# A change to a kernel

A Trainium2 kernel in Tile. Each change is traced through the code before it is run; then its result is given, and at the end why.

## The inputs

From the reference program:

~~~python
kernel_name = 'mk_hybrid_d1_jaxref_r4_5aaeb0'
~~~

The reference program's inputs, by name, type and shape:

~~~text
L0_attn_a_x: float32 [2, 2048, 256]
L0_attn_a_w_in: float32 [768, 256]
L0_attn_a_b_in: float32 [768]
L0_attn_a_w_out: float32 [256, 256]
L0_attn_a_b_out: float32 [256]
L0_attn_b_Wq: float32 [256, 256]
L0_attn_b_bq: float32 [256]
L0_attn_b_Wk: float32 [256, 256]
L0_attn_b_bk: float32 [256]
L0_attn_b_Wv: float32 [256, 256]
L0_attn_b_bv: float32 [256]
L0_attn_b_temperature: float32 [16, 1, 1]
L0_ffn_W_fc: float32 [1024, 256]
L0_ffn_W_proj: float32 [256, 1024]
~~~

## The kernel

This version passes the check below.

~~~python
from contextlib import ExitStack
import concourse.bass as bass
import concourse.tile as tile
from concourse import mybir
from concourse.masks import make_identity
from concourse._compat import with_exitstack
F32 = mybir.dt.float32
BF16 = mybir.dt.bfloat16
AF = mybir.ActivationFunctionType
ALU = mybir.AluOpType
AX = mybir.AxisListType
PSUM = bass.MemoryType.PSUM
DRAM = bass.MemoryType.DRAM
P = 128
NB = 2
T = 2048
D = 256
H = 16
DH = 16
F = 1024
GB = 4
EPS = 1e-5
GROUPS = [(0, 0, 4), (0, 4, 4), (0, 8, 4), (0, 12, 4), (1, 0, 4), (1, 4, 4), (1, 8, 4), (1, 12, 2), (1, 14, 2)]
PREP = [(b, t, 4) for b in range(NB) for t in range(0, T // P, 4)]
PR, PM, PO = 3, 1, 1
SB = 6
GAP = 2
RATIO = 0.55
RATES = (1.7, 3.8), (2.2, 4.8)
LOG = 1
AHEAD = 300
@with_exitstack
def hybrid_kernel(ctx: ExitStack, tc: tile.TileContext, x, wq, wk, wv, bq, bk, bv, wo, bo,
                  Wq, bq2, Wk, bk2, Wv, bv2, temp, wfc, wproj, out):
    nc = tc.nc
    V, S, G, PE = nc.vector, nc.scalar, nc.gpsimd, nc.tensor
    cp = ctx.enter_context(tc.tile_pool(name="const", bufs=1))
    sp = ctx.enter_context(tc.tile_pool(name="s", bufs=1))
    gp = ctx.enter_context(tc.tile_pool(name="g", bufs=1))
    dp = ctx.enter_context(tc.tile_pool(name="d", bufs=1, space=DRAM))
    pr = ctx.enter_context(tc.tile_pool(name="pr", bufs=PR, space=PSUM))
    pm = ctx.enter_context(tc.tile_pool(name="pm", bufs=PM, space=PSUM))
    po = ctx.enter_context(tc.tile_pool(name="po", bufs=PO, space=PSUM))
    ident = cp.tile([P, P], F32, name="ident")
    make_identity(nc, ident)
    mhalf = cp.tile([P, GB], F32, name="mhalf")
    G.memset(mhalf, -0.5)
    def add(out, a, b):
        G.tensor_tensor(out, a, b, ALU.add)
    def wload(w, n, name, eng=nc.sync):
        k = w.shape[0] // P
        t = cp.tile([P, k, n], F32, name=name)
        eng.dma_start(t, w.rearrange("(k p) n -> p k n", p=P))
        return t
    def colbias(b, name):
        t = cp.tile([P, 2], F32, name=name)
        nc.sync.dma_start(t, b.rearrange("(m p) -> p m", p=P))
        return t
    def rowbias(bs, name):
        t = cp.tile([P, len(bs) * D], F32, name=name)
        for i, b in enumerate(bs):
            nc.sync.dma_start(t[:, i * D:(i + 1) * D], b.partition_broadcast(P))
        return t
    xf = x.rearrange("b t d -> (b t) d")
    of = out.rearrange("b t d -> (b t) d")
    x0 = [sp.tile([P, 2, GB, D], F32, tag="s", bufs=SB, name=f"x0_{i}") for i in range(2)]
    for gl in range(4):
        (nc.sync, S)[gl % 2].dma_start(x0[gl // 2][:, gl % 2], xf[gl * 512:(gl + 1) * 512, :].rearrange(
            "(t p) d -> p t d", p=P))
    wk_s, wq_s = wload(wk, D, "wk_s"), wload(wq, D, "wq_s")
    bk_s, bq_s = colbias(bk, "bk_s"), colbias(bq, "bq_s")
    wv_s = wload(wv, D, "wv_s", S)
    bv_s = rowbias([bv], "bv_s")
    wo_s = wload(wo, D, "wo_s", S)
    bo_s = rowbias([bo], "bo_s")
    wfc_s = wload(wfc, F, "wfc_s", S)
    wproj_s = wload(wproj, D, "wproj_s", S)
    wkv_s = cp.tile([P, 2, 2 * D], F32, name="wkv_s")
    S.dma_start(wkv_s[:, :, 0:D], Wk.rearrange("(k p) n -> p k n", p=P))
    S.dma_start(wkv_s[:, :, D:2 * D], Wv.rearrange("(k p) n -> p k n", p=P))
    wq2_s = wload(Wq, D, "wq2_s", S)
    bkv_s = rowbias([bk2, bv2], "bkv_s")
    bq2_s = colbias(bq2, "bq2_s")
    ntemp = cp.tile([P, H], F32, name="ntemp")
    nc.sync.dma_start(ntemp, temp.rearrange("h a b -> (h a b)").partition_broadcast(P))
    G.tensor_scalar(ntemp, ntemp, -1.0, 1.0, ALU.mult, ALU.mult)
    qk_d = [dp.tile([2, H, 3, DH, T], BF16, name=f"qk_d{b}") for b in range(NB)]
    v_d = dp.tile([NB * T, D], F32, name="v_d")
    def norm(X, xh, nb, nm):
        st = gp.tile([P, GB, 6], F32, tag="st", bufs=2, name=f"st_{nm}")
        mv = gp.tile([P, GB, 2], F32, tag="mv", bufs=2, name=f"mv_{nm}")
        rs = gp.tile([P, 2, GB], F32, tag="rs", bufs=2, name=f"rs_{nm}")
        for t in range(nb):
            V.bn_stats(st[:, t, :], X[:, t, :])
        for t in range(nb):
            V.bn_aggr(mv[:, t, :], st[:, t, :])
        G.tensor_scalar(rs[:, 0, 0:nb], mv[:, 0:nb, 1], EPS, 1.0, ALU.add, ALU.mult)
        G.tensor_tensor(rs[:, 1, 0:nb], rs[:, 0, 0:nb], mhalf[:, 0:nb], ALU.pow)
        G.tensor_scalar(rs[:, 0, 0:nb], mv[:, 0:nb, 0], -1.0, 1.0, ALU.mult, ALU.mult)
        for t in range(nb):
            vec().tensor_scalar(xh[:, t, :], X[:, t, :], rs[:, 0, t:t + 1], rs[:, 1, t:t + 1], ALU.add, ALU.mult)
    def psum(nm):
        return pm.tile([P, 512], F32, tag="pm", name=f"ps_{nm}")
    def transposed(xh, xT, nb, nm):
        for c in range(2):
            ps = psum(f"t{nm}_{c}")
            for t in range(nb):
                PE.transpose(ps[:, t * P:(t + 1) * P], xh[:, t, c * P:(c + 1) * P], ident)
            S.copy(xT[:, c, 0:nb * P], ps[:, 0:nb * P])
            yield .11 * nb, 0
    def new_xT(nm):
        return gp.tile([P, 2, GB * P], F32, tag="xT", bufs=2, name=f"xT_{nm}")
    def split(src, nm, eng):
        parts = gp.tile([P, 3, 512], BF16, tag="parts", bufs=2, name=f"parts_{nm}")
        rem = gp.tile([P, 512], F32, tag="rem", bufs=1, name=f"rem_{nm}")
        eng.tensor_scalar(parts[:, 0, :], src, 1.0, 1.0, ALU.mult, ALU.mult)
        eng.tensor_tensor(rem, src, parts[:, 0, :], ALU.subtract)
        eng.tensor_scalar(parts[:, 1, :], rem, 1.0, 1.0, ALU.mult, ALU.mult)
        eng.tensor_tensor(parts[:, 2, :], rem, parts[:, 1, :], ALU.subtract)
        return parts
    def rows_of(dram, b, t0, nb):
        r = (b * T // P + t0) * P
        return dram[r:r + nb * P, :].rearrange("(t p) d -> p t d", p=P)
    def proj_qk(b, t0, i, m, xT, eng, pool=psum):
        w, bb = ((wk_s, bk_s), (wq_s, bq_s))[i]
        nm = f"qk{b}_{t0}_{m}_{i}"
        ps = pool(nm)
        for c in range(2):
            PE.matmul(ps[:, 0:512], w[:, c, m * P:(m + 1) * P], xT[:, c, :], start=(c == 0), stop=(c == 1))
        qf = gp.tile([P, 512], F32, tag="qf", bufs=2, name=f"qf_{nm}")
        S.activation(qf, ps[:, 0:512], AF.Identity, bias=bb[:, m:m + 1])
        parts = split(qf, nm, eng)
        for r in range(3):
            nc.sync.dma_start(qk_d[b][i, m * 8:(m + 1) * 8, r, :, t0 * P:t0 * P + 512], parts[:, r, :])
    def proj_v(b, t0, t2, xT):
        ps = psum(f"v{b}_{t0}_{t2}")
        for t in range(2):
            tt = t2 * 2 + t
            for c in range(2):
                PE.matmul(ps[:, t * D:(t + 1) * D], xT[:, c, tt * P:(tt + 1) * P], wv_s[:, c, :],
                          start=(c == 0), stop=(c == 1))
        vs = gp.tile([P, 2, D], F32, tag="qf", bufs=2, name=f"vs_{b}_{t0}_{t2}")
        S.copy(vs.rearrange("p t d -> p (t d)"), ps)
        for t in range(2):
            add(vs[:, t, :], vs[:, t, :], bv_s)
        nc.sync.dma_start(rows_of(v_d, b, t0 + 2 * t2, 2), vs)
    def prep_a(b, t0):
        nm = f"a{b}_{t0}"
        X = gp.tile([P, GB, D], F32, tag="xa", bufs=2, name=f"xa_{nm}")
        nc.sync.dma_start(X, rows_of(xf, b, t0, 4))
        norm(X, X, 4, nm)
        yield 0, 3.7
        xT = new_xT(nm)
        yield from transposed(X, xT, 4, nm)
        for i in range(2):
            for m in range(2):
                proj_qk(b, t0, i, m, xT, G)
                yield 1.7, 3.6
        for t2 in range(2):
            proj_v(b, t0, t2, xT)
            yield 1.7, 1.4
    def rest_a(xT0):
        for t0 in range(0, 16, 4):
            proj_qk(0, t0, 0, 1, xT0[:, t0 // 2:t0 // 2 + 2, :], G)
            yield 1.7, 3.6
        for t0 in range(0, 16, 4):
            for m in range(2):
                if (t0, m) != (0, 0):
                    proj_qk(0, t0, 1, m, xT0[:, t0 // 2:t0 // 2 + 2, :], G)
                    yield 1.7, 3.6
        for t0 in range(0, 16, 4):
            for t2 in range(2):
                proj_v(0, t0, t2, xT0[:, t0 // 2:t0 // 2 + 2, :])
                yield 1.7, 1.4
    def row(lhsT, rhs, scale, ma, nm):
        s_ = sp.tile([P, T], F32, tag="s", bufs=SB, name=f"s_{nm}")
        for hf in range(2):
            ps = pr.tile([P, 1024], F32, tag="pr", name=f"psr_{nm}_{hf}")
            for c in range(2):
                at[0] = PE.matmul(ps[:, c * 512:(c + 1) * 512], lhsT,
                                  rhs[:, hf * 1024 + c * 512:hf * 1024 + (c + 1) * 512], start=True, stop=True)
            V.tensor_scalar(s_[:, hf * 1024:(hf + 1) * 1024], ps, scale, None, ALU.mult, ALU.min,
                            accum_out=ma[:, hf:hf + 1])
        return s_
    def row_pair(rows, scale, nm):
        ma = sp.tile([P, 2, 2], F32, tag="ma", bufs=4, name=f"ma_{nm}")
        mn = sp.tile([P, 2], F32, tag="mn", bufs=4, name=f"mn_{nm}")
        s2 = [row(rows[r][0], rows[r][1], scale, ma[:, r, :], f"{nm}_{r}") for r in range(2)]
        V.tensor_tensor(mn, ma[:, :, 0], ma[:, :, 1], ALU.min)
        for r in range(2):
            S.activation(s2[r], s2[r], AF.Exp, bias=mn[:, r:r + 1], scale=-1.0, accum_out=rows[r][2])
        return s2
    def load_rep_inner(dst, src):
        nc.sync.dma_start(dst[0:48], src)
        nc.sync.dma_start(dst[48:96], src)
        nc.sync.dma_start(dst[96:128], src[0:32])
    def load_rep_outer(dst, src):
        for i, p in enumerate((0, 0, 0, 1, 1, 1, 2, 2)):
            nc.sync.dma_start(dst[i * 16:(i + 1) * 16], src[p * 16:(p + 1) * 16])
    def attn_a(g):
        b, t0, nb = GROUPS[g]
        R = gp.tile([P, GB, H], F32, tag="R", bufs=3, name=f"R_{g}")
        st[g] = R
        rows = []
        for h in range(H):
            kst = sp.tile([P, T], BF16, tag="stk", bufs=6, name=f"kst_{g}_{h}")
            load_rep_inner(kst, qk_d[b][0, h].rearrange("r d t -> (r d) t"))
            qst = sp.tile([P, 512], BF16, tag="qst", bufs=3, name=f"qst_{g}_{h}")
            load_rep_outer(qst[:, 0:nb * P],
                           qk_d[b][1, h].rearrange("r d t -> (r d) t")[:, t0 * P:(t0 + nb) * P])
            for t in range(nb):
                rows.append((qst[:, t * P:(t + 1) * P], kst, R[:, t, h:h + 1]))
                if len(rows) == 2:
                    row_pair(rows, -0.25, f"a{g}_{h}_{t}")
                    rows = []
                    yield
    def post_a(g):
        b, t0, nb = GROUPS[g]
        R = st[g]
        ri = gp.tile([P, GB, H], F32, tag="ri", bufs=2, name=f"ri_{g}")
        V.reciprocal(ri[:, 0:nb], R[:, 0:nb])
        vec().tensor_tensor(ri[:, 0:nb], ri[:, 0:nb], R[:, 0:nb], ALU.mult)
        o = gp.tile([P, GB, D], F32, tag="xa", bufs=2, name=f"o_{g}")
        nc.sync.dma_start(o[:, 0:nb], rows_of(v_d, b, t0, nb))
        xr = gp.tile([P, GB, D], F32, tag="xr", bufs=4, name=f"xr_{g}")
        st[g] = xr
        nc.sync.dma_start(xr[:, 0:nb], rows_of(xf, b, t0, nb))
        for t in range(nb):
            ov = o[:, t, :].rearrange("p (h d) -> p h d", d=DH)
            vec().tensor_tensor(ov, ov, ri[:, t, :].unsqueeze(2).to_broadcast([P, H, DH]), ALU.mult)
        yield 0, .7 * nb
        oT = new_xT(f"o{g}")
        yield from transposed(o, oT, nb, f"o{g}")
        for t2 in range(nb // 2):
            ps = psum(f"o{g}_{t2}")
            for t in range(2):
                tt = t2 * 2 + t
                for c in range(2):
                    PE.matmul(ps[:, t * D:(t + 1) * D], oT[:, c, tt * P:(tt + 1) * P], wo_s[:, c, :],
                              start=(c == 0), stop=(c == 1))
            os_ = gp.tile([P, 2, D], F32, tag="qf", bufs=2, name=f"os_{g}_{t2}")
            S.copy(os_.rearrange("p t d -> p (t d)"), ps)
            for t in range(2):
                add(os_[:, t, :], os_[:, t, :], bo_s)
            xv = xr[:, t2 * 2:t2 * 2 + 2, :]
            add(xv, xv, os_)
            yield 1.7, 2.5
    def ffn(g, k):
        nb = GROUPS[g][2]
        nm = f"{k}_{g}"
        w = nb * P
        xr = st[g]
        xh = gp.tile([P, GB, D], F32, tag="xh", bufs=1, name=f"xh_{nm}")
        norm(xr, xh, nb, f"f{nm}")
        yield 0, 1.5 + .54 * nb
        xT = new_xT(f"f{nm}")
        yield from transposed(xh, xT, nb, f"f{nm}")
        h = gp.tile([P, F // P, 512], F32, tag="h", bufs=1, name=f"h_{nm}")
        for f in range(F // P):
            ps = psum(f"h{nm}_{f}")
            for c in range(2):
                PE.matmul(ps[:, 0:w], wfc_s[:, c, f * P:(f + 1) * P], xT[:, c, 0:w], start=(c == 0), stop=(c == 1))
            rl = gp.tile([P, 512], F32, tag="rl", bufs=2, name=f"rl_{nm}_{f}")
            S.activation(rl[:, 0:w], ps[:, 0:w], AF.Relu)
            vec().tensor_tensor(h[:, f, 0:w], rl[:, 0:w], rl[:, 0:w], ALU.mult)
            yield .43 * nb, .31 * nb
        for t2 in range(nb // 2):
            ps = psum(f"y{nm}_{t2}")
            for t in range(2):
                tt = t2 * 2 + t
                for f in range(F // P):
                    PE.matmul(ps[:, t * D:(t + 1) * D], h[:, f, tt * P:(tt + 1) * P], wproj_s[:, f, :],
                              start=(f == 0), stop=(f == F // P - 1))
                    if f % 4 == 3 and (t, f) != (1, F // P - 1):
                        yield 1.7, 0, True
            y = gp.tile([P, 512], F32, tag="y", bufs=2, name=f"y_{nm}_{t2}")
            S.copy(y, ps)
            acc = gp.tile([P, 512], F32, tag="acc", bufs=1, name=f"acc_{nm}_{t2}")
            mem = gp.tile([P, 512], F32, tag="mem", bufs=1, name=f"mem_{nm}_{t2}")
            spk = gp.tile([P, 512], F32, tag="spk", bufs=1, name=f"spk_{nm}_{t2}")
            vec().tensor_scalar(acc, y, 1.0, None, ALU.is_gt)
            yield 1.7, 1.5
            for k in range(4):
                e = vec()
                e.tensor_scalar(mem, y if k == 0 else mem, 0.9, 1.0, ALU.mult, ALU.mult)
                e.tensor_tensor(mem, mem, y, ALU.add)
                e.tensor_tensor(mem, mem, acc if k == 0 else spk, ALU.subtract)
                e.tensor_scalar(spk, mem, 1.0, None, ALU.is_gt)
                e.tensor_tensor(acc, acc, spk, ALU.add)
                yield 0, 5.5
            vec().tensor_scalar(acc, acc, 0.2, 1.0, ALU.mult, ALU.mult)
            xv = xr[:, t2 * 2:t2 * 2 + 2, :].rearrange("p t d -> p (t d)")
            add(xv, xv, acc)
            yield 0, 1.7
    def prep_b(g):
        nb = GROUPS[g][2]
        xr = st[g]
        xh = gp.tile([P, GB, D], F32, tag="xh", bufs=1, name=f"xhb_{g}")
        norm(xr, xh, nb, f"b{g}")
        yield 0, 1.5 + .54 * nb
        xT = new_xT(f"b{g}")
        yield from transposed(xh, xT, nb, f"b{g}")
        qT = gp.tile([P, 2, 512], F32, tag="qT", bufs=2, name=f"qT_{g}")
        kv_d = []
        for t in range(nb):
            nm = f"b{g}_{t}"
            ps = psum(f"kv{nm}")
            for c in range(2):
                PE.matmul(ps, xT[:, c, t * P:(t + 1) * P], wkv_s[:, c, :], start=(c == 0), stop=(c == 1))
            kv = gp.tile([P, 512], F32, tag="qf", bufs=2, name=f"kv_{nm}")
            S.copy(kv, ps)
            add(kv, kv, bkv_s)
            parts = split(kv, nm, vec())
            kd = dp.tile([2, 3, P, D], BF16, tag="kvd", bufs=12, name=f"kvd_{nm}")
            for i in range(2):
                nc.sync.dma_start(kd[i].rearrange("r p d -> p r d"), parts[:, :, i * D:(i + 1) * D])
            kv_d.append(kd)
            yield 1.7, 4.7
        for m in range(2):
            ps = psum(f"q2{g}_{m}")
            for c in range(2):
                PE.matmul(ps[:, 0:nb * P], wq2_s[:, c, m * P:(m + 1) * P], xT[:, c, 0:nb * P],
                          start=(c == 0), stop=(c == 1))
            S.activation(qT[:, m, 0:nb * P], ps[:, 0:nb * P], AF.Identity, bias=bq2_s[:, m:m + 1])
            yield .43 * nb, 0
        sb[g] = kv_d, qT
    def attn_b(g):
        b, t0, nb = GROUPS[g]
        kv_d, qT = sb[g]
        xr = st[g]
        for t in range(nb):
            hd = t0 + t
            kst = sp.tile([P, T], BF16, tag="stk", bufs=6, name=f"kb_{g}_{t}")
            vst = sp.tile([P, T], BF16, tag="stk", bufs=6, name=f"vb_{g}_{t}")
            rows = kv_d[t].rearrange("i r (d j) c -> i (r d) (j c)", d=DH)
            load_rep_outer(kst, rows[0])
            load_rep_inner(vst, rows[1])
            acc = po.tile([P, 512], F32, tag="po", name=f"po_{g}_{t}")
            rr = sp.tile([P, 2 * 8], F32, tag="rr", bufs=2, name=f"rr_{g}_{t}")
            ri = sp.tile([P, 2 * 8], F32, tag="rri", bufs=2, name=f"rri_{g}_{t}")
            qb = qT[:, :, t * P:(t + 1) * P].rearrange("p m (d j) -> p m d j", j=8)
            def outs(j, e2):
                nm = f"b{g}_{t}_{j}"
                qs = sp.tile([P, 2, 2, DH], F32, tag="qs", bufs=3, name=f"qs_{nm}")
                with tc.high_priority(AHEAD):
                    V.reciprocal(ri[:, 2 * j:2 * j + 2], rr[:, 2 * j:2 * j + 2])
                    G.tensor_tensor(qs, qb[:, :, :, j].unsqueeze(2).to_broadcast([P, 2, 2, DH]),
                                    ri[:, 2 * j:2 * j + 2].unsqueeze(2).unsqueeze(3).to_broadcast([P, 2, 2, DH]),
                                    ALU.mult)
                for r in range(2):
                    w = qs[:, r].rearrange("p u d -> p (u d)")
                    for c in range(4):
                        PE.matmul(acc[32 * c:32 * (c + 1), :], w, e2[r][:, c * 512:(c + 1) * 512],
                                  start=(j == 0 and r == 0), stop=(j == 7 and r == 1))
            def last():
                ob = gp.tile([P, 512], F32, tag="ob", bufs=2, name=f"ob_{g}_{t}")
                S.copy(ob, acc)
                od = dp.tile([DH, T], F32, tag="od", bufs=4, name=f"od_{g}_{t}")
                for c in range(4):
                    nc.sync.dma_start(od[:, c * 512:(c + 1) * 512], ob[32 * c:32 * c + DH, :])
                ot = gp.tile([P, D], F32, tag="ot", bufs=2, name=f"ot_{g}_{t}")
                nc.sync.dma_start(ot, od.rearrange("d (j c) -> (d j) c", c=D))
                add(xr[:, t, :], xr[:, t, :], ot)
            held = []
            for j in range(8):
                e2 = row_pair([(kst[:, (2 * j + r) * P:(2 * j + r + 1) * P], vst, rr[:, 2 * j + r:2 * j + r + 1])
                               for r in range(2)], ntemp[:, hd:hd + 1], f"b{g}_{t}_{j}")
                held.append((j, e2))
                if j > 0:
                    outs(*held.pop(0))
                if j == 7:
                    outs(*held.pop(0))
                    last()
                yield
    def store(g):
        b, t0, nb = GROUPS[g]
        nc.sync.dma_start(rows_of(of, b, t0, nb), st[g][:, 0:nb])
        yield 0, 0
    st, sb, at = {}, {}, [None]
    hot = [True]
    def vec():
        return V if hot[0] else G
    def add(out, a, b):
        vec().tensor_tensor(out, a, b, ALU.add)
    xT0 = gp.tile([P, F // P, 512], F32, tag="h", bufs=1, name="xT0")
    def wide(nm):
        return pr.tile([P, 1024], F32, tag="pr", name=f"ps_{nm}")
    for gl in range(4):
        X = x0[gl // 2][:, gl % 2]
        hot[0] = False
        norm(X, X, 4, f"a0_{gl}")
        hot[0] = True
        ps = wide(f"t0_{gl}")
        for c in range(2):
            for t in range(4):
                PE.transpose(ps[:, c * 512 + t * P:c * 512 + (t + 1) * P], X[:, t, c * P:(c + 1) * P], ident)
        S.copy(xT0[:, 2 * gl:2 * gl + 2, :].rearrange("p c t -> p (c t)"), ps)
        for i in range(2 if gl == 0 else 1):
            proj_qk(0, 4 * gl, i, 0, xT0[:, 2 * gl:2 * gl + 2, :], V, wide)
    hot[0] = False
    class Lane:
        def __init__(self):
            self.jobs, self.held = [], False
        def ready(self):
            return bool(self.jobs) and self.jobs[0].ready()
        def step(self):
            job = self.jobs[0]
            cost = job.step()
            self.held = bool(cost) and len(cost) > 2
            if cost is None:
                self.jobs.pop(0)
            return cost or (0, 0)
    feeding = [None]
    class Job:
        def __init__(self, *stages, done=None):
            self.stages, self.done, self.wait = list(stages), done, 0
        def ready(self):
            if self.wait > now[0]:
                return False
            return not self.stages or not self.stages[0][1] or feeding[0] in (None, self)
        def step(self):
            if not self.stages:
                if self.done:
                    self.done()
                return None
            gen, feed = self.stages[0]
            if feed:
                feeding[0] = self
            cost = next(gen, None)
            if cost is None:
                self.stages.pop(0)
                self.wait = now[0] + GAP
                if feed:
                    feeding[0] = None
                return 0, 0
            return cost
    now = [0]
    main, side = Lane(), Lane()
    ready_b = {}
    side.jobs.append(Job((rest_a(xT0), True)))
    for b, t0, _ in PREP[4:]:
        side.jobs.append(Job((prep_a(b, t0), False)))
    def stage2(g):
        def done():
            ready_b[g] = now[0] + GAP
        return Job((post_a(g), False), (ffn(g, 1), True), (prep_b(g), False), done=done)
    def work(budget):
        while (main.jobs or side.jobs) and min(budget) > 0:
            lane = main if main.held else side if side.held else main if main.ready() else side
            if not (lane.held or lane.ready()):
                return
            if at[0] is not None:
                with tc.issue_after(at[0].ins):
                    cost = lane.step()
            else:
                cost = lane.step()
            budget[0] -= cost[0]
            budget[1] -= cost[1]
    n = len(GROUPS)
    a_g = b_g = 0
    gen_a = gen_b = None
    budget = [0, 0]
    credit = 0
    while b_g < n:
        if gen_b is None and ready_b.get(b_g, 1 << 30) <= now[0]:
            gen_b = attn_b(b_g)
        if gen_a is None and a_g < n:
            gen_a = attn_a(a_g)
        if gen_a is not None and gen_b is not None:
            credit += RATIO
            pick_b = credit >= 1
            credit -= pick_b
        else:
            pick_b = gen_b is not None
        now[0] += 1
        if pick_b:
            if next(gen_b, 0) == 0:
                gen_b = None
                side.jobs.append(Job((ffn(b_g, 2), True), (store(b_g), False)))
                b_g += 1
                continue
        elif gen_a is not None:
            if next(gen_a, 0) == 0:
                gen_a = None
                main.jobs.append(stage2(a_g))
                a_g += 1
                continue
        rate = RATES[0] if a_g < n else RATES[1]
        for i in range(2):
            budget[i] = min(budget[i] + rate[i], 2 * rate[i])
        if LOG:
            print(now[0], "B" if pick_b else "A" if gen_a else "-", a_g, b_g, len(main.jobs), len(side.jobs), [round(x, 1) for x in budget])
        work(budget)
    hot[0] = True
    while main.jobs or side.jobs:
        now[0] += GAP
        work([1e9, 1e9])
_INS = ["x", "wq", "wk", "wv", "bq", "bk", "bv", "wo", "bo", "Wq", "bq2", "Wk", "bk2", "Wv", "bv2", "temp",
        "wfc", "wproj"]
def kernel(L0_attn_a_x, L0_attn_a_w_in, L0_attn_a_b_in, L0_attn_a_w_out, L0_attn_a_b_out, L0_attn_b_Wq,
           L0_attn_b_bq, L0_attn_b_Wk, L0_attn_b_bk, L0_attn_b_Wv, L0_attn_b_bv, L0_attn_b_temperature,
           L0_ffn_W_fc, L0_ffn_W_proj):
    import numpy as np
    import concourse.bacc as bacc
    from concourse.bass_utils import run_bass_kernel_spmd
    w = np.asarray(L0_attn_a_w_in).reshape(H, 3, DH, D)
    b = np.asarray(L0_attn_a_b_in).reshape(H, 3, DH)
    arrays = {
        "x": L0_attn_a_x,
        "wq": w[:, 0].reshape(D, D).T, "wk": w[:, 1].reshape(D, D).T, "wv": w[:, 2].reshape(D, D).T,
        "bq": b[:, 0].reshape(D), "bk": b[:, 1].reshape(D), "bv": b[:, 2].reshape(D),
        "wo": np.asarray(L0_attn_a_w_out).T, "bo": L0_attn_a_b_out,
        "Wq": L0_attn_b_Wq, "bq2": L0_attn_b_bq, "Wk": L0_attn_b_Wk, "bk2": L0_attn_b_bk,
        "Wv": L0_attn_b_Wv, "bv2": L0_attn_b_bv, "temp": L0_attn_b_temperature,
        "wfc": np.asarray(L0_ffn_W_fc).T, "wproj": np.asarray(L0_ffn_W_proj).T,
    }
    nc = bacc.Bacc("TRN2", target_bir_lowering=False, num_devices=1)
    ins, args = {}, []
    for name in _INS:
        a = np.ascontiguousarray(arrays[name])
        ins[f"in_{name}"] = a
        args.append(nc.dram_tensor(f"in_{name}", a.shape, mybir.dt.from_np(a.dtype), kind="ExternalInput").ap())
    args.append(nc.dram_tensor("out_0", (NB, T, D), F32, kind="ExternalOutput").ap())
    with tile.TileContext(nc, schedule_with_timeline_sim=True) as tc:
        hybrid_kernel(tc, *args)
    r = run_bass_kernel_spmd(nc, [ins], core_ids=[0])
    return r.results[0]["out_0"]
~~~

## The check

Each version is built for the chip and then run in the instruction-level simulator with its race detector on. The run must end, and the outputs must be finite and agree with the reference within bounds. A version can fail by a data race, a semaphore race, a deadlock, NaN or inf, wrong values, a read of memory that it has not written, or a refusal by the build. The simulator fills memory that was never written with NaN and refuses most reads of bytes that still belong to an earlier tile. Tile gives a tile its slot at its first write; tiles of one tag take their slots in the order in which the code first writes them, while other ready work may be reordered; a deadlock over slots is found when the kernel is built. The race detector takes semaphore waits and drains, with what follows from them, as order. Queue order serves between TensorE's matmuls and transposes, except in the row-tile case below; on another engine it does not order a compute instruction's write after an earlier compute instruction's read, whatever the distance. It also counts as data races, when nothing orders them, two engines on one PSUM bank and 32-partition quadrant, reads included; two matmuls from different row tiles of one tiling mode into one bank and quadrant; and two Pool instructions in which different Q7 cores both read or both write the same 16 partitions, the cores being counted from each operand's start partition. A wait on an engine's compute instruction covers its earlier compute instructions. Most reads of SBUF or PSUM bytes last written under another tensor's name are refused, padding included.

## Change 1, to the kernel above

~~~diff
--- before.py
+++ after.py
@@ -23,11 +23,13 @@
 GROUPS = [(0, 0, 4), (0, 4, 4), (0, 8, 4), (0, 12, 4), (1, 0, 4), (1, 4, 4), (1, 8, 4), (1, 12, 2), (1, 14, 2)]
 PREP = [(b, t, 4) for b in range(NB) for t in range(0, T // P, 4)]
 PR, PM, PO = 3, 1, 1
-SB = 6
+SB, XR, STK = 7, 3, 6
 GAP = 2
 RATIO = 0.55
 RATES = (1.7, 3.8), (2.2, 4.8)
-LOG = 1
+CAP = 0.5
+LATE = 4, 6
+LOG = 0
 AHEAD = 300
 @with_exitstack
 def hybrid_kernel(ctx: ExitStack, tc: tile.TileContext, x, wq, wk, wv, bq, bk, bv, wo, bo,
@@ -127,11 +129,14 @@
         ps = pool(nm)
         for c in range(2):
             PE.matmul(ps[:, 0:512], w[:, c, m * P:(m + 1) * P], xT[:, c, :], start=(c == 0), stop=(c == 1))
+            if c == 0:
+                yield .86, 0, True
         qf = gp.tile([P, 512], F32, tag="qf", bufs=2, name=f"qf_{nm}")
         S.activation(qf, ps[:, 0:512], AF.Identity, bias=bb[:, m:m + 1])
         parts = split(qf, nm, eng)
         for r in range(3):
             nc.sync.dma_start(qk_d[b][i, m * 8:(m + 1) * 8, r, :, t0 * P:t0 * P + 512], parts[:, r, :])
+        yield .86, 3.6
     def proj_v(b, t0, t2, xT):
         ps = psum(f"v{b}_{t0}_{t2}")
         for t in range(2):
@@ -139,11 +144,14 @@
             for c in range(2):
                 PE.matmul(ps[:, t * D:(t + 1) * D], xT[:, c, tt * P:(tt + 1) * P], wv_s[:, c, :],
                           start=(c == 0), stop=(c == 1))
+            if t == 0:
+                yield .86, 0, True
         vs = gp.tile([P, 2, D], F32, tag="qf", bufs=2, name=f"vs_{b}_{t0}_{t2}")
         S.copy(vs.rearrange("p t d -> p (t d)"), ps)
         for t in range(2):
             add(vs[:, t, :], vs[:, t, :], bv_s)
         nc.sync.dma_start(rows_of(v_d, b, t0 + 2 * t2, 2), vs)
+        yield .86, 1.4
     def prep_a(b, t0):
         nm = f"a{b}_{t0}"
         X = gp.tile([P, GB, D], F32, tag="xa", bufs=2, name=f"xa_{nm}")
@@ -154,42 +162,40 @@
         yield from transposed(X, xT, 4, nm)
         for i in range(2):
             for m in range(2):
-                proj_qk(b, t0, i, m, xT, G)
-                yield 1.7, 3.6
+                yield from proj_qk(b, t0, i, m, xT, G)
         for t2 in range(2):
-            proj_v(b, t0, t2, xT)
-            yield 1.7, 1.4
+            yield from proj_v(b, t0, t2, xT)
     def rest_a(xT0):
         for t0 in range(0, 16, 4):
-            proj_qk(0, t0, 0, 1, xT0[:, t0 // 2:t0 // 2 + 2, :], G)
-            yield 1.7, 3.6
+            yield from proj_qk(0, t0, 0, 1, xT0[:, t0 // 2:t0 // 2 + 2, :], G)
         for t0 in range(0, 16, 4):
             for m in range(2):
                 if (t0, m) != (0, 0):
-                    proj_qk(0, t0, 1, m, xT0[:, t0 // 2:t0 // 2 + 2, :], G)
-                    yield 1.7, 3.6
+                    yield from proj_qk(0, t0, 1, m, xT0[:, t0 // 2:t0 // 2 + 2, :], G)
         for t0 in range(0, 16, 4):
             for t2 in range(2):
-                proj_v(0, t0, t2, xT0[:, t0 // 2:t0 // 2 + 2, :])
-                yield 1.7, 1.4
-    def row(lhsT, rhs, scale, ma, nm):
-        s_ = sp.tile([P, T], F32, tag="s", bufs=SB, name=f"s_{nm}")
-        for hf in range(2):
-            ps = pr.tile([P, 1024], F32, tag="pr", name=f"psr_{nm}_{hf}")
-            for c in range(2):
-                at[0] = PE.matmul(ps[:, c * 512:(c + 1) * 512], lhsT,
-                                  rhs[:, hf * 1024 + c * 512:hf * 1024 + (c + 1) * 512], start=True, stop=True)
-            V.tensor_scalar(s_[:, hf * 1024:(hf + 1) * 1024], ps, scale, None, ALU.mult, ALU.min,
-                            accum_out=ma[:, hf:hf + 1])
-        return s_
-    def row_pair(rows, scale, nm):
+                yield from proj_v(0, t0, t2, xT0[:, t0 // 2:t0 // 2 + 2, :])
+    def row_pair(rows, scale, nm, out=None):
         ma = sp.tile([P, 2, 2], F32, tag="ma", bufs=4, name=f"ma_{nm}")
         mn = sp.tile([P, 2], F32, tag="mn", bufs=4, name=f"mn_{nm}")
-        s2 = [row(rows[r][0], rows[r][1], scale, ma[:, r, :], f"{nm}_{r}") for r in range(2)]
-        V.tensor_tensor(mn, ma[:, :, 0], ma[:, :, 1], ALU.min)
-        for r in range(2):
-            S.activation(s2[r], s2[r], AF.Exp, bias=mn[:, r:r + 1], scale=-1.0, accum_out=rows[r][2])
-        return s2
+        s2 = []
+        for r, (lhsT, rhs, _) in enumerate(rows):
+            s_ = sp.tile([P, T], F32, tag="s", bufs=SB, name=f"s_{nm}_{r}")
+            s2.append(s_)
+            for hf in range(2):
+                ps = pr.tile([P, 1024], F32, tag="pr", name=f"psr_{nm}_{r}_{hf}")
+                for c in range(2):
+                    at[0] = PE.matmul(ps[:, c * 512:(c + 1) * 512], lhsT,
+                                      rhs[:, hf * 1024 + c * 512:hf * 1024 + (c + 1) * 512], start=True, stop=True)
+                V.tensor_scalar(s_[:, hf * 1024:(hf + 1) * 1024], ps, scale, None, ALU.mult, ALU.min,
+                                accum_out=ma[:, r, hf:hf + 1])
+                if (r, hf) == (1, 1):
+                    V.tensor_tensor(mn, ma[:, :, 0], ma[:, :, 1], ALU.min)
+                    for i in range(2):
+                        S.activation(s2[i], s2[i], AF.Exp, bias=mn[:, i:i + 1], scale=-1.0, accum_out=rows[i][2])
+                    if out:
+                        out(s2)
+                yield
     def load_rep_inner(dst, src):
         nc.sync.dma_start(dst[0:48], src)
         nc.sync.dma_start(dst[48:96], src)
@@ -203,7 +209,7 @@
         st[g] = R
         rows = []
         for h in range(H):
-            kst = sp.tile([P, T], BF16, tag="stk", bufs=6, name=f"kst_{g}_{h}")
+            kst = sp.tile([P, T], BF16, tag="stk", bufs=STK, name=f"kst_{g}_{h}")
             load_rep_inner(kst, qk_d[b][0, h].rearrange("r d t -> (r d) t"))
             qst = sp.tile([P, 512], BF16, tag="qst", bufs=3, name=f"qst_{g}_{h}")
             load_rep_outer(qst[:, 0:nb * P],
@@ -211,9 +217,8 @@
             for t in range(nb):
                 rows.append((qst[:, t * P:(t + 1) * P], kst, R[:, t, h:h + 1]))
                 if len(rows) == 2:
-                    row_pair(rows, -0.25, f"a{g}_{h}_{t}")
+                    yield from row_pair(rows, -0.25, f"a{g}_{h}_{t}")
                     rows = []
-                    yield
     def post_a(g):
         b, t0, nb = GROUPS[g]
         R = st[g]
@@ -222,7 +227,7 @@
         vec().tensor_tensor(ri[:, 0:nb], ri[:, 0:nb], R[:, 0:nb], ALU.mult)
         o = gp.tile([P, GB, D], F32, tag="xa", bufs=2, name=f"o_{g}")
         nc.sync.dma_start(o[:, 0:nb], rows_of(v_d, b, t0, nb))
-        xr = gp.tile([P, GB, D], F32, tag="xr", bufs=4, name=f"xr_{g}")
+        xr = gp.tile([P, GB, D], F32, tag="xr", bufs=XR, name=f"xr_{g}")
         st[g] = xr
         nc.sync.dma_start(xr[:, 0:nb], rows_of(xf, b, t0, nb))
         for t in range(nb):
@@ -238,19 +243,21 @@
                 for c in range(2):
                     PE.matmul(ps[:, t * D:(t + 1) * D], oT[:, c, tt * P:(tt + 1) * P], wo_s[:, c, :],
                               start=(c == 0), stop=(c == 1))
+                if t == 0:
+                    yield .86, 0, True
             os_ = gp.tile([P, 2, D], F32, tag="qf", bufs=2, name=f"os_{g}_{t2}")
             S.copy(os_.rearrange("p t d -> p (t d)"), ps)
             for t in range(2):
                 add(os_[:, t, :], os_[:, t, :], bo_s)
             xv = xr[:, t2 * 2:t2 * 2 + 2, :]
             add(xv, xv, os_)
-            yield 1.7, 2.5
+            yield .86, 2.5
     def ffn(g, k):
         nb = GROUPS[g][2]
         nm = f"{k}_{g}"
         w = nb * P
         xr = st[g]
-        xh = gp.tile([P, GB, D], F32, tag="xh", bufs=1, name=f"xh_{nm}")
+        xh = gp.tile([P, GB, D], F32, tag="xa", bufs=2, name=f"xh_{nm}")
         norm(xr, xh, nb, f"f{nm}")
         yield 0, 1.5 + .54 * nb
         xT = new_xT(f"f{nm}")
@@ -260,10 +267,12 @@
             ps = psum(f"h{nm}_{f}")
             for c in range(2):
                 PE.matmul(ps[:, 0:w], wfc_s[:, c, f * P:(f + 1) * P], xT[:, c, 0:w], start=(c == 0), stop=(c == 1))
+                if c == 0:
+                    yield .215 * nb, 0, True
             rl = gp.tile([P, 512], F32, tag="rl", bufs=2, name=f"rl_{nm}_{f}")
             S.activation(rl[:, 0:w], ps[:, 0:w], AF.Relu)
             vec().tensor_tensor(h[:, f, 0:w], rl[:, 0:w], rl[:, 0:w], ALU.mult)
-            yield .43 * nb, .31 * nb
+            yield .215 * nb, .31 * nb
         for t2 in range(nb // 2):
             ps = psum(f"y{nm}_{t2}")
             for t in range(2):
@@ -271,15 +280,15 @@
                 for f in range(F // P):
                     PE.matmul(ps[:, t * D:(t + 1) * D], h[:, f, tt * P:(tt + 1) * P], wproj_s[:, f, :],
                               start=(f == 0), stop=(f == F // P - 1))
-                    if f % 4 == 3 and (t, f) != (1, F // P - 1):
-                        yield 1.7, 0, True
+                    if f % 2 == 1 and (t, f) != (1, F // P - 1):
+                        yield .86, 0, True
             y = gp.tile([P, 512], F32, tag="y", bufs=2, name=f"y_{nm}_{t2}")
             S.copy(y, ps)
             acc = gp.tile([P, 512], F32, tag="acc", bufs=1, name=f"acc_{nm}_{t2}")
             mem = gp.tile([P, 512], F32, tag="mem", bufs=1, name=f"mem_{nm}_{t2}")
             spk = gp.tile([P, 512], F32, tag="spk", bufs=1, name=f"spk_{nm}_{t2}")
             vec().tensor_scalar(acc, y, 1.0, None, ALU.is_gt)
-            yield 1.7, 1.5
+            yield .86, 1.5
             for k in range(4):
                 e = vec()
                 e.tensor_scalar(mem, y if k == 0 else mem, 0.9, 1.0, ALU.mult, ALU.mult)
@@ -295,7 +304,7 @@
     def prep_b(g):
         nb = GROUPS[g][2]
         xr = st[g]
-        xh = gp.tile([P, GB, D], F32, tag="xh", bufs=1, name=f"xhb_{g}")
+        xh = gp.tile([P, GB, D], F32, tag="xa", bufs=2, name=f"xhb_{g}")
         norm(xr, xh, nb, f"b{g}")
         yield 0, 1.5 + .54 * nb
         xT = new_xT(f"b{g}")
@@ -307,6 +316,8 @@
             ps = psum(f"kv{nm}")
             for c in range(2):
                 PE.matmul(ps, xT[:, c, t * P:(t + 1) * P], wkv_s[:, c, :], start=(c == 0), stop=(c == 1))
+                if c == 0:
+                    yield .86, 0, True
             kv = gp.tile([P, 512], F32, tag="qf", bufs=2, name=f"kv_{nm}")
             S.copy(kv, ps)
             add(kv, kv, bkv_s)
@@ -315,63 +326,68 @@
             for i in range(2):
                 nc.sync.dma_start(kd[i].rearrange("r p d -> p r d"), parts[:, :, i * D:(i + 1) * D])
             kv_d.append(kd)
-            yield 1.7, 4.7
+            yield .86, 4.7
         for m in range(2):
             ps = psum(f"q2{g}_{m}")
             for c in range(2):
                 PE.matmul(ps[:, 0:nb * P], wq2_s[:, c, m * P:(m + 1) * P], xT[:, c, 0:nb * P],
                           start=(c == 0), stop=(c == 1))
+                if c == 0:
+                    yield .215 * nb, 0, True
             S.activation(qT[:, m, 0:nb * P], ps[:, 0:nb * P], AF.Identity, bias=bq2_s[:, m:m + 1])
-            yield .43 * nb, 0
+            yield .215 * nb, 0
         sb[g] = kv_d, qT
     def attn_b(g):
+        for t in range(GROUPS[g][2]):
+            yield from attn_b_block(g, t)
+    def attn_b_block(g, t):
         b, t0, nb = GROUPS[g]
         kv_d, qT = sb[g]
         xr = st[g]
-        for t in range(nb):
-            hd = t0 + t
-            kst = sp.tile([P, T], BF16, tag="stk", bufs=6, name=f"kb_{g}_{t}")
-            vst = sp.tile([P, T], BF16, tag="stk", bufs=6, name=f"vb_{g}_{t}")
-            rows = kv_d[t].rearrange("i r (d j) c -> i (r d) (j c)", d=DH)
-            load_rep_outer(kst, rows[0])
-            load_rep_inner(vst, rows[1])
-            acc = po.tile([P, 512], F32, tag="po", name=f"po_{g}_{t}")
-            rr = sp.tile([P, 2 * 8], F32, tag="rr", bufs=2, name=f"rr_{g}_{t}")
-            ri = sp.tile([P, 2 * 8], F32, tag="rri", bufs=2, name=f"rri_{g}_{t}")
-            qb = qT[:, :, t * P:(t + 1) * P].rearrange("p m (d j) -> p m d j", j=8)
-            def outs(j, e2):
-                nm = f"b{g}_{t}_{j}"
-                qs = sp.tile([P, 2, 2, DH], F32, tag="qs", bufs=3, name=f"qs_{nm}")
-                with tc.high_priority(AHEAD):
-                    V.reciprocal(ri[:, 2 * j:2 * j + 2], rr[:, 2 * j:2 * j + 2])
-                    G.tensor_tensor(qs, qb[:, :, :, j].unsqueeze(2).to_broadcast([P, 2, 2, DH]),
-                                    ri[:, 2 * j:2 * j + 2].unsqueeze(2).unsqueeze(3).to_broadcast([P, 2, 2, DH]),
-                                    ALU.mult)
-                for r in range(2):
-                    w = qs[:, r].rearrange("p u d -> p (u d)")
-                    for c in range(4):
-                        PE.matmul(acc[32 * c:32 * (c + 1), :], w, e2[r][:, c * 512:(c + 1) * 512],
-                                  start=(j == 0 and r == 0), stop=(j == 7 and r == 1))
-            def last():
-                ob = gp.tile([P, 512], F32, tag="ob", bufs=2, name=f"ob_{g}_{t}")
-                S.copy(ob, acc)
-                od = dp.tile([DH, T], F32, tag="od", bufs=4, name=f"od_{g}_{t}")
+        hd = t0 + t
+        kst = sp.tile([P, T], BF16, tag="stk", bufs=STK, name=f"kb_{g}_{t}")
+        vst = sp.tile([P, T], BF16, tag="stk", bufs=STK, name=f"vb_{g}_{t}")
+        rows = kv_d[t].rearrange("i r (d j) c -> i (r d) (j c)", d=DH)
+        load_rep_outer(kst, rows[0])
+        load_rep_inner(vst, rows[1])
+        acc = po.tile([P, 512], F32, tag="po", name=f"po_{g}_{t}")
+        rr = sp.tile([P, 2 * 8], F32, tag="rr", bufs=2, name=f"rr_{g}_{t}")
+        ri = sp.tile([P, 2 * 8], F32, tag="rri", bufs=2, name=f"rri_{g}_{t}")
+        qb = qT[:, :, t * P:(t + 1) * P].rearrange("p m (d j) -> p m d j", j=8)
+        def outs(j, e2):
+            nm = f"b{g}_{t}_{j}"
+            qs = sp.tile([P, 2, 2, DH], F32, tag="qs", bufs=3, name=f"qs_{nm}")
+            def scaled():
+                V.reciprocal(ri[:, 2 * j:2 * j + 2], rr[:, 2 * j:2 * j + 2])
+                G.tensor_tensor(qs, qb[:, :, :, j].unsqueeze(2).to_broadcast([P, 2, 2, DH]),
+                                ri[:, 2 * j:2 * j + 2].unsqueeze(2).unsqueeze(3).to_broadcast([P, 2, 2, DH]),
+                                ALU.mult)
+            def product(r):
+                w = qs[:, r].rearrange("p u d -> p (u d)")
                 for c in range(4):
-                    nc.sync.dma_start(od[:, c * 512:(c + 1) * 512], ob[32 * c:32 * c + DH, :])
-                ot = gp.tile([P, D], F32, tag="ot", bufs=2, name=f"ot_{g}_{t}")
-                nc.sync.dma_start(ot, od.rearrange("d (j c) -> (d j) c", c=D))
-                add(xr[:, t, :], xr[:, t, :], ot)
-            held = []
-            for j in range(8):
-                e2 = row_pair([(kst[:, (2 * j + r) * P:(2 * j + r + 1) * P], vst, rr[:, 2 * j + r:2 * j + r + 1])
-                               for r in range(2)], ntemp[:, hd:hd + 1], f"b{g}_{t}_{j}")
-                held.append((j, e2))
-                if j > 0:
-                    outs(*held.pop(0))
-                if j == 7:
-                    outs(*held.pop(0))
-                    last()
-                yield
+                    PE.matmul(acc[32 * c:32 * (c + 1), :], w, e2[r][:, c * 512:(c + 1) * 512],
+                              start=(j == 0 and r == 0), stop=(j == 7 and r == 1))
+            later(LATE[0], scaled)
+            later(LATE[1], lambda: product(0))
+            later(LATE[1] + 1, lambda: product(1))
+            if j == 7:
+                later(LATE[1] + 2, last)
+        def last():
+            ob = gp.tile([P, 512], F32, tag="ob", bufs=1, name=f"ob_{g}_{t}")
+            S.copy(ob, acc)
+            od = dp.tile([DH, T], F32, tag="od", bufs=4, name=f"od_{g}_{t}")
+            for c in range(4):
+                nc.sync.dma_start(od[:, c * 512:(c + 1) * 512], ob[32 * c:32 * c + DH, :])
+            ot = gp.tile([P, D], F32, tag="ot", bufs=2, name=f"ot_{g}_{t}")
+            nc.sync.dma_start(ot, od.rearrange("d (j c) -> (d j) c", c=D))
+            add(xr[:, t, :], xr[:, t, :], ot)
+            left[g] -= 1
+            if not left[g]:
+                side.jobs.append(Job((ffn(g, 2), True), (store(g), False)))
+        for j in range(8):
+            yield from row_pair([(kst[:, (2 * j + r) * P:(2 * j + r + 1) * P], vst,
+                                  rr[:, 2 * j + r:2 * j + r + 1]) for r in range(2)], ntemp[:, hd:hd + 1],
+                                f"b{g}_{t}_{j}", lambda e2, j=j: outs(j, e2))
     def store(g):
         b, t0, nb = GROUPS[g]
         nc.sync.dma_start(rows_of(of, b, t0, nb), st[g][:, 0:nb])
@@ -396,7 +412,8 @@
                 PE.transpose(ps[:, c * 512 + t * P:c * 512 + (t + 1) * P], X[:, t, c * P:(c + 1) * P], ident)
         S.copy(xT0[:, 2 * gl:2 * gl + 2, :].rearrange("p c t -> p (c t)"), ps)
         for i in range(2 if gl == 0 else 1):
-            proj_qk(0, 4 * gl, i, 0, xT0[:, 2 * gl:2 * gl + 2, :], V, wide)
+            for _ in proj_qk(0, 4 * gl, i, 0, xT0[:, 2 * gl:2 * gl + 2, :], V, wide):
+                pass
     hot[0] = False
     class Lane:
         def __init__(self):
@@ -457,40 +474,52 @@
             budget[0] -= cost[0]
             budget[1] -= cost[1]
     n = len(GROUPS)
+    left = [nb for _, _, nb in GROUPS]
+    due = []
+    def later(k, f):
+        due.append((half[0] + k, f))
+    def flush(until):
+        for e in sorted((e for e in due if e[0] <= until), key=lambda e: e[0]):
+            due.remove(e)
+            e[1]()
+    half = [0]
     a_g = b_g = 0
-    gen_a = gen_b = None
+    gen_a = gen_b = gen = None
     budget = [0, 0]
     credit = 0
     while b_g < n:
-        if gen_b is None and ready_b.get(b_g, 1 << 30) <= now[0]:
-            gen_b = attn_b(b_g)
-        if gen_a is None and a_g < n:
-            gen_a = attn_a(a_g)
-        if gen_a is not None and gen_b is not None:
-            credit += RATIO
-            pick_b = credit >= 1
-            credit -= pick_b
-        else:
-            pick_b = gen_b is not None
-        now[0] += 1
-        if pick_b:
-            if next(gen_b, 0) == 0:
+        if half[0] % 4 == 0:
+            if gen_b is None and ready_b.get(b_g, 1 << 30) <= now[0]:
+                gen_b = attn_b(b_g)
+            if gen_a is None and a_g < n:
+                gen_a = attn_a(a_g)
+            if gen_a is not None and gen_b is not None:
+                credit += RATIO
+                gen = gen_b if credit >= 1 else gen_a
+                credit -= credit >= 1
+            else:
+                gen = gen_b or gen_a
+        if gen is not None and next(gen, 0) == 0:
+            if gen is gen_b:
                 gen_b = None
-                side.jobs.append(Job((ffn(b_g, 2), True), (store(b_g), False)))
                 b_g += 1
-                continue
-        elif gen_a is not None:
-            if next(gen_a, 0) == 0:
+            else:
                 gen_a = None
                 main.jobs.append(stage2(a_g))
                 a_g += 1
-                continue
+            continue
+        half[0] += 1
+        now[0] = half[0] // 4
+        flush(half[0])
         rate = RATES[0] if a_g < n else RATES[1]
         for i in range(2):
-            budget[i] = min(budget[i] + rate[i], 2 * rate[i])
+            budget[i] = min(budget[i] + rate[i] / 4, rate[i] * CAP)
         if LOG:
-            print(now[0], "B" if pick_b else "A" if gen_a else "-", a_g, b_g, len(main.jobs), len(side.jobs), [round(x, 1) for x in budget])
+            print(now[0], half[0], "B" if gen is gen_b else "A" if gen_a else "-", a_g, b_g, len(main.jobs), len(side.jobs), [round(x, 1) for x in budget])
         work(budget)
+    while due:
+        half[0] += 1
+        flush(half[0])
     hot[0] = True
     while main.jobs or side.jobs:
         now[0] += GAP
~~~

### Trace

1. The diff by hunk.
- Constants: `SB` 6→7, `XR` 3 (was `bufs=4`), `STK` 6 (same value), `CAP`, `LATE = 4, 6`, `LOG = 0`.
- `proj_qk`, `proj_v`: become generators with a held yield between matmuls (tag `pm`).
- `prep_a`, `rest_a`: `yield from` these.
- `row` is folded into `row_pair`, a generator with four yields per pair and an `out` callback (tags `s`, `pr`, `ma`, `mn`).
- `post_a`, `ffn`, `prep_b`: finer held yields; `xh` moves from its own tag to `xa`, `bufs=2`.
- `attn_b`: per-block generator; scale, products and `last` are deferred by `later`; `ob` goes to 1 buffer; `ffn(g, 2)` is queued from `last`.
- Setup: the generator is drained by `for _ in proj_qk(...)`.
- Main loop: quarter steps in `half`, budget cap `rate[i] * CAP`, `flush`, and a final drain of `due`.

2. Space per partition. `s` gains 2048·4 = 8192 B. `xr` loses 4·256·4 = 4096 B, `xh` loses 4096 B and `ob` loses 2048 B. Net is −2048 B. PSUM pools are unchanged: pr 3·2 banks, pm 1, po 1, which is 8.

3. New names. `later`, `half` and `left` are bound after the functions that use them (`due` just before them), but those functions first run inside the `while b_g < n` loop, after binding. `lambda e2, j=j: outs(j, e2)` fixes `j`, and `product(0)`/`product(1)` are bound inside one `outs` call. Setup passes `wide`, and its loop consumes every yield, so the matmuls, `split` and DMA are all traced. Nothing is dropped.

4. The one `pm` slot is now live over yields. Can the other lane ask for it in between? The yields between matmuls carry `True`, so `self.held` is set, and `lane = main if main.held else side if side.held` resumes that lane first. Attention writes `pr` and `po` only. In `proj_v`, t=0 finishes both its matmuls before t=1 starts in the same bank. The Trainium skill's PSUM page says `first_mm` clears bits and not data, so the finished half stays. Closed.

5. Deferred work in `attn_b`. Pair 0 runs at half 0..3, and `out` is called at half 3: scaled is due at 7, products at 9 and 10. Pair 1 occupies 4..7 and pair 2 occupies 8..11. Flush 9 follows the iteration at 8, so at most p0 (2), p1 (2) and p2's first, 5 tiles, are live in `s` of 7. `scaled` reads `rr` after the two Exp that fill it. For j=7 called at H, the products come at H+6 and H+7 and `last` at H+8. The next block's j=0 calls `out` no earlier than H+4, so its first product is at H+10, after `S.copy(ob, acc)`. One `po` slot suffices. At j=7, r=1, `stop` closes the group. The final `while due` loop flushes the tail, so the `ffn(g, 2)` job of the last group is appended before the last drain.

6. Selection. `half[0] % 4 == 0` picks a generator and each pair has four yields, so a generator ends exactly at a multiple of four. The `continue` leaves `half` alone and the next pass reselects. No stale `gen` is advanced.

7. Tag `xa` with 2 slots now serves X, o, xh and xhb. Can three be live in code order? Each lane runs one job stage at a time, and each stage's tile dies after its `transposed`. Two lanes give at most two. The same count holds for `xT`.

8. DRAM order: does `rest_a` stay ahead of `attn_a(0)`? Quarter budget is (.425, .95), capped at (.85, 1.9). One `proj_qk` costs (1.72, 3.6), about 4 quarters. Head 8 starts at unit 16 and needs four k projections and one q, about 20 quarters or 5 units. All of `rest_a` takes about 77 quarters, unit 20, before group 1 and `post_a(0)` at 32.

9. Does `prep_a(1, ...)` finish before group 4? Each takes about 35 quarters with its gap. By unit 32 about 1.25 are done. Then `stage2(0)` has priority: post_a ≈10 quarters, ffn ≈114, prep_b ≈32, three gaps ≈20, about 44 units.
- stage2(0) 32–76, stage2(1) 76–120, stage2(2) 120–164; side work gets about 22 quarters in the gaps of each.
- B0 starts near 78 at share .55 and ends near 136. A2 ends near 118 and A3 near 189.
- The side lane has about 20 quarters left at 164, so the last `prep_a` ends near 170. Group 4 begins near 189. The margin is about 19 units, and less if gap work delays main by a unit or two per stage. The estimate holds.

10. `XR = 3`: can xr_3 wait for ever for xr_0? `post_a(3)` is traced near 189, while `store(0)` comes later, near 232, after `ffn(3, 1)` in the code. The fatal case would be `ffn(3, 1)` written before `ffn(0, 2)`: `h` has one slot in code order, and `ffn(3, 1)` needs xr_3.
- `ffn(0, 2)` starts near 170 in the side lane and sets `feeding[0]`, so `ffn(3, 1)` is not ready until it has ended, near 203.
- What `post_a(3)` holds meanwhile is the two `qf` slots (`os_`, waiting for `add(xv, xv, os_)`). `ffn(0, 2)` and `store(0)` use no `qf`, and o_3, its oT and `ps` are released without xr_3. So store(0) can be scheduled and frees the slot.

11. A middle trip: stage2(3) ends its `prep_b` near 241. In that gap side pops the finished store job and starts `ffn(1, 2)` (B1 ended near 194), taking `feeding`. A4 ends near 260, so `ffn(4, 1)` follows. The pattern repeats: `ffn(2, 2)` near 311 against A5 near 331, then `ffn(3, 2)` near 381 against A6 near 390.

12. Last trips: stage2(7) is already queued when stage2(6) ends. The gap after `prep_b(6)` lets side start `ffn(4, 2)` before `post_a(7)`, since the main job's `wait` is `now + GAP` and side was already past its own wait. Likewise `ffn(5, 2)` starts before `ffn(8, 1)`. The needed order comes from the gap, on the estimated pacing. Closed.

13. Other rings: `qT` has 2 slots, and prep_b(2) near 156–164 follows B0's end near 136. `R` 3: R_3 is written from 118 on, after `post_a(0)` near 34. `ob` with one slot waits only for DMA reads already traced.

14. Operands and arithmetic are unchanged: the Pool multiply in `scaled` reads SBUF only, and PSUM is read by V and S. Removing `tc.high_priority` changes only scheduling priority.

15. Weighing. No fault is found. The riskiest new access is the xr_3 load into xr_0's slot; `feeding[0] in (None, self)`, with `ffn(0, 2)` starting first, closes it. Residual risk is the estimated pacing: a slip at group 3 or group 4 would give a slot deadlock or a read of unwritten `qk_d`. The forecast is a pass.

Verdict before the run: it passes the check (chance of passing: 77 in 100).

### Result

The version passed the check.

## Why change 1 passed

A near version read memory that it had not written, or went out of bounds:

~~~text
RuntimeError: Attempt to read data for psum tensor po_0_1_4131 (id: 466) accessed memory that's potentially conflicting with
  - po_0_0_3519 (line 351, id: 392)
~~~

From that version to this one:

~~~diff
--- before.py
+++ after.py
@@ -339,52 +339,54 @@
         sb[g] = kv_d, qT
     def attn_b(g):
+        for t in range(GROUPS[g][2]):
+            yield from attn_b_block(g, t)
+    def attn_b_block(g, t):
         b, t0, nb = GROUPS[g]
         kv_d, qT = sb[g]
         xr = st[g]
-        for t in range(nb):
-            hd = t0 + t
-            kst = sp.tile([P, T], BF16, tag="stk", bufs=STK, name=f"kb_{g}_{t}")
-            vst = sp.tile([P, T], BF16, tag="stk", bufs=STK, name=f"vb_{g}_{t}")
-            rows = kv_d[t].rearrange("i r (d j) c -> i (r d) (j c)", d=DH)
-            load_rep_outer(kst, rows[0])
-            load_rep_inner(vst, rows[1])
-            acc = po.tile([P, 512], F32, tag="po", name=f"po_{g}_{t}")
-            rr = sp.tile([P, 2 * 8], F32, tag="rr", bufs=2, name=f"rr_{g}_{t}")
-            ri = sp.tile([P, 2 * 8], F32, tag="rri", bufs=2, name=f"rri_{g}_{t}")
-            qb = qT[:, :, t * P:(t + 1) * P].rearrange("p m (d j) -> p m d j", j=8)
-            def outs(j, e2):
-                nm = f"b{g}_{t}_{j}"
-                qs = sp.tile([P, 2, 2, DH], F32, tag="qs", bufs=3, name=f"qs_{nm}")
-                def scaled():
-                    V.reciprocal(ri[:, 2 * j:2 * j + 2], rr[:, 2 * j:2 * j + 2])
-                    G.tensor_tensor(qs, qb[:, :, :, j].unsqueeze(2).to_broadcast([P, 2, 2, DH]),
-                                    ri[:, 2 * j:2 * j + 2].unsqueeze(2).unsqueeze(3).to_broadcast([P, 2, 2, DH]),
-                                    ALU.mult)
-                def product(r):
-                    w = qs[:, r].rearrange("p u d -> p (u d)")
-                    for c in range(4):
-                        PE.matmul(acc[32 * c:32 * (c + 1), :], w, e2[r][:, c * 512:(c + 1) * 512],
-                                  start=(j == 0 and r == 0), stop=(j == 7 and r == 1))
-                later(LATE[0], scaled)
-                later(LATE[1], lambda: product(0))
-                later(LATE[1] + 1, lambda: product(1))
-                if j == 7:
-                    later(LATE[1] + 2, last)
-            def last():
-                ob = gp.tile([P, 512], F32, tag="ob", bufs=1, name=f"ob_{g}_{t}")
-                S.copy(ob, acc)
-                od = dp.tile([DH, T], F32, tag="od", bufs=4, name=f"od_{g}_{t}")
+        hd = t0 + t
+        kst = sp.tile([P, T], BF16, tag="stk", bufs=STK, name=f"kb_{g}_{t}")
+        vst = sp.tile([P, T], BF16, tag="stk", bufs=STK, name=f"vb_{g}_{t}")
+        rows = kv_d[t].rearrange("i r (d j) c -> i (r d) (j c)", d=DH)
+        load_rep_outer(kst, rows[0])
+        load_rep_inner(vst, rows[1])
+        acc = po.tile([P, 512], F32, tag="po", name=f"po_{g}_{t}")
+        rr = sp.tile([P, 2 * 8], F32, tag="rr", bufs=2, name=f"rr_{g}_{t}")
+        ri = sp.tile([P, 2 * 8], F32, tag="rri", bufs=2, name=f"rri_{g}_{t}")
+        qb = qT[:, :, t * P:(t + 1) * P].rearrange("p m (d j) -> p m d j", j=8)
+        def outs(j, e2):
+            nm = f"b{g}_{t}_{j}"
+            qs = sp.tile([P, 2, 2, DH], F32, tag="qs", bufs=3, name=f"qs_{nm}")
+            def scaled():
+                V.reciprocal(ri[:, 2 * j:2 * j + 2], rr[:, 2 * j:2 * j + 2])
+                G.tensor_tensor(qs, qb[:, :, :, j].unsqueeze(2).to_broadcast([P, 2, 2, DH]),
+                                ri[:, 2 * j:2 * j + 2].unsqueeze(2).unsqueeze(3).to_broadcast([P, 2, 2, DH]),
+                                ALU.mult)
+            def product(r):
+                w = qs[:, r].rearrange("p u d -> p (u d)")
                 for c in range(4):
-                    nc.sync.dma_start(od[:, c * 512:(c + 1) * 512], ob[32 * c:32 * c + DH, :])
-                ot = gp.tile([P, D], F32, tag="ot", bufs=2, name=f"ot_{g}_{t}")
-                nc.sync.dma_start(ot, od.rearrange("d (j c) -> (d j) c", c=D))
-                add(xr[:, t, :], xr[:, t, :], ot)
-                left[g] -= 1
-                if not left[g]:
-                    side.jobs.append(Job((ffn(g, 2), True), (store(g), False)))
-            for j in range(8):
-                yield from row_pair([(kst[:, (2 * j + r) * P:(2 * j + r + 1) * P], vst,
-                                      rr[:, 2 * j + r:2 * j + r + 1]) for r in range(2)], ntemp[:, hd:hd + 1],
-                                    f"b{g}_{t}_{j}", lambda e2, j=j: outs(j, e2))
+                    PE.matmul(acc[32 * c:32 * (c + 1), :], w, e2[r][:, c * 512:(c + 1) * 512],
+                              start=(j == 0 and r == 0), stop=(j == 7 and r == 1))
+            later(LATE[0], scaled)
+            later(LATE[1], lambda: product(0))
+            later(LATE[1] + 1, lambda: product(1))
+            if j == 7:
+                later(LATE[1] + 2, last)
+        def last():
+            ob = gp.tile([P, 512], F32, tag="ob", bufs=1, name=f"ob_{g}_{t}")
+            S.copy(ob, acc)
+            od = dp.tile([DH, T], F32, tag="od", bufs=4, name=f"od_{g}_{t}")
+            for c in range(4):
+                nc.sync.dma_start(od[:, c * 512:(c + 1) * 512], ob[32 * c:32 * c + DH, :])
+            ot = gp.tile([P, D], F32, tag="ot", bufs=2, name=f"ot_{g}_{t}")
+            nc.sync.dma_start(ot, od.rearrange("d (j c) -> (d j) c", c=D))
+            add(xr[:, t, :], xr[:, t, :], ot)
+            left[g] -= 1
+            if not left[g]:
+                side.jobs.append(Job((ffn(g, 2), True), (store(g), False)))
+        for j in range(8):
+            yield from row_pair([(kst[:, (2 * j + r) * P:(2 * j + r + 1) * P], vst,
+                                  rr[:, 2 * j + r:2 * j + r + 1]) for r in range(2)], ntemp[:, hd:hd + 1],
+                                f"b{g}_{t}_{j}", lambda e2, j=j: outs(j, e2))
     def store(g):
         b, t0, nb = GROUPS[g]
~~~

The weak point is what deferred work sees. `scaled`, `product` and `last` run 4 to 8 quarter steps after `outs` queues them, by way of `later`. Python reads their free names `acc`, `rr`, `ri`, `qb` and `t` when they run.

With the last `outs` of a block at step H, its products are due at H+6 and H+7 and `last` at H+8. The next block may start at H+1, or at H+5 after one `attn_a` pair. In the near version the loop over `t` sat in one `attn_b`, so that start rebound `acc` to the next tile. Late matmuls and `S.copy(ob, acc)` then named po_0_1 while the single `po` slot held sums made under po_0_0. The message names exactly this pair; whether an accumulating matmul or the copy made the read is not printed.

`yield from attn_b_block(g, t)` gives every block its own call, hence its own cells, so late closures keep the old `acc`, `rr`, `ri`, `qb` and `t`. The next block's first product falls at H+10 or later, after the copy. The deciding rule is Python's closure scope, seen in the code, plus the checker's refusal of another tensor's bytes. A chip run of either version: not run.

The trace in hindsight. The forecast was right. Step 5 came nearest: its H+6, H+7, H+8 and H+10 recount correctly and show that one `po` slot suffices, given that each closure still holds its own block's tiles. That premise was never tested. Step 3 checked that `later`, `half`, `due` and `left` are bound in time, but of the values that change from block to block or pair to pair it examined only `j` and `r` ("`lambda e2, j=j: outs(j, e2)` fixes `j`") and left out `acc`, `rr`, `ri`, `qb` and `t`, the names that broke the near version. The final step named the xr_3 slot as riskiest instead. Steps 8 to 12 rest on estimated pacing; the pass settles that, in this build, neither a slot deadlock nor an unwritten `qk_d` read occurs.

To carry over. When a change defers work through closures in a generator that moves on to another block, list every free variable of each closure and check that the block has its own scope until the last deferred call has run.
